# A change to a kernel

A Trainium2 kernel in raw Bass for eight cores. Each change is traced through the code before it is run; then its result is given, and at the end why.

## The inputs

From the reference program:

~~~python
kernel_name = 'mk_recurrent_d2_jaxref_r8_a1a90c'
~~~

The reference program's inputs, by name, type and shape, before any split over the cores:

~~~text
L0_attn_x: float32 [4, 1024, 128]
L0_attn_g1: float32 [128]
L0_attn_b1: float32 [128]
L0_attn_Wqkv_a: float32 [128, 384]
L0_attn_bqkv_a: float32 [384]
L0_attn_Wp_a: float32 [128, 128]
L0_attn_bp_a: float32 [128]
L0_attn_Wqkv_s: float32 [128, 384]
L0_attn_bqkv_s: float32 [384]
L0_attn_Wo_s: float32 [128, 128]
L0_attn_bo_s: float32 [128]
L0_attn_Wo: float32 [128, 128]
L0_attn_bo: float32 [128]
L0_attn_gm: float32 [128]
L0_attn_bm: float32 [128]
L0_attn_W1: float32 [128, 512]
L0_attn_b1m: float32 [512]
L0_attn_W2: float32 [512, 128]
L0_attn_b2m: float32 [128]
L0_ffn_W_fc: float32 [512, 128]
L0_ffn_ln_w: float32 [512]
L0_ffn_ln_b: float32 [512]
L0_ffn_W_proj: float32 [128, 512]
L1_attn_wq: float32 [1024, 128]
L1_attn_wk: float32 [1024, 128]
L1_attn_wv: float32 [1024, 128]
L1_attn_wo: float32 [128, 1024]
L1_ffn_w_gate: float32 [352, 128]
L1_ffn_w_up: float32 [352, 128]
L1_ffn_w_down: float32 [128, 352]
~~~

## The kernel

This version passes the check below. Parts that the changes do not touch are left out, as marked.

~~~python
from contextlib import ExitStack
import numpy as np
import concourse.bass as bass
from concourse import mybir
F32 = mybir.dt.float32
F32R = mybir.dt.float32r
BF16 = mybir.dt.bfloat16
I32 = mybir.dt.int32
ALU = mybir.AluOpType
ACT = mybir.ActivationFunctionType
X = mybir.AxisListType.X
NB, L, C = 1, 1024, 128
NCORES, NSEQ = 8, 4
P = 128
T = L // P
H0, E0 = 16, 8
GH = 4
HH = 2 * GH
H1, E1 = 16, 64
FF, FB = 512, 4
# ... lines 21 to 26 left out
C_ID, C_KLE, C_JGT, C_BLK, C_CAUS, C_SELA, C_SELB, C_HM, C_HMS, C_H4, C_PICK = (
    0, 128, 256, 384, 512, 768, 896, 1024, 1032, 1040, 1044)
C_N = 1046
# ... lines 30 to 36 left out
JOBS = (
# ... lines 38 to 41 left out
    + [("xnT", "v", 1), ("v0", "v", 3), ("v1", "v", 2),
# ... lines 43 to 60 left out
    def __init__(self, sem, per_seq, before=0):
        self.sem, self.per_seq, self.before = sem, per_seq, before
# ... lines 63 to 109 left out
def program(nc, x, head_w, wv_t, wo_t, wtab, vtab, rtab, ctab, w_gate, w_up, w_down, out):
    with ExitStack() as ctx:
# ... lines 112 to 115 left out
        def sig(name, per_seq, before=0):
            return Signal(sem(name), per_seq, before)
        cst = sb("cst", [P, C_N])
        vec = sb("vec", [P, V_N])
        row = sb("row", [P, R_N])
        ident = cst[:, C_ID:C_ID + P]
        hmask = cst[:, C_HM:C_HM + HH]
        hmask_s = cst[:, C_HMS:C_HMS + HH]
        gmask = cst[:, C_H4:C_H4 + GH]
        ident_b = sb("ident_b", [P, P], BF16)
        causal_b = sb("causal_b", [P, 2 * P], BF16)
        sel = [cst[:, C_SELA:C_SELA + P], cst[:, C_SELB:C_SELB + P]]
# ... lines 128 to 143 left out
        hst = sb("hst", [P, 5, T])
        xnT = sb("xnT", [P, L])
# ... lines 146 to 154 left out
        wstage = ((xn[:, :, :].rearrange("p t c -> p (t c)"), slice(0, T * C)), (wdn_rest[:, :], slice(T * C, WN)))
# ... lines 156 to 158 left out
        probs = sb("probs", [P, 12 * 512])
        quarter = [probs[:, k * 512:(k + 1) * 512].rearrange("p (j r) -> p j r", j=GH) for k in range(12)]
        am = quarter[0:8]
        pr = quarter[0:3]
        whole = quarter[3:9]
        sum_flat = sumT[:, :].rearrange("p (k j r) -> p k j r", k=2, j=GH)
        own_p = quarter[9:12] + [sum_flat[:, k, :, :] for k in range(2)]
        nmx = sb("nmx", [P, 4, GH])
# ... lines 167 to 179 left out
        qfm = [w[:, k * GH:(k + 1) * GH, :] for k in range(2) for w in (x1, s0, gate)]
        with ExitStack() as layer0:
# ... lines 182 to 184 left out
            wfc = wts[:, W_FC:W_FC + FF]
# ... lines 186 to 192 left out
            hid = big0[:, :].rearrange("p (t n) -> p t n", t=T)
# ... lines 194 to 196 left out
            rdenT, qf, kf, z0, z1, z2, z3, zfree, ktok_, state_ = (work[:, k * L:(k + 1) * L] for k in range(10))
# ... lines 198 to 205 left out
            own_p = own_p + [linT[:, 0:GH * P].rearrange("p (j r) -> p j r", j=GH)]
# ... lines 207 to 237 left out
        def bank(n):
            return pair[n // 2][:, n % 2, :]
        def jflat(name):
            where = JOBS[JOB[name]][2]
            return bank(int(where[1])) if isinstance(where, str) else flat(where)
# ... lines 243 to 250 left out
        tern_ready = sem("ternary_ready")
# ... lines 252 to 273 left out
        win_exp = sig("win_exp", 32)
        win_tr = sig("win_tr", 32)
        win_w = sig("win_probsT", 32)
        win_own = sig("win_own_masked", 32)
# ... lines 278 to 288 left out
        qfm_ready = sig("qfm_ready", T)
        win_pv = sig("win_pv", T)
        win_whole_used = sig("win_probsT_used", T)
        win_out = sig("win_out", T)
        lin_a = sig("lin_a", 32)
        lin_am = sig("lin_masked_by_vector", 24)
        lin_raw = sig("lin_copied", T)
        lin_own = sig("lin_masked_by_gpsimd", T)
        lin_padded = sig("lin_values_padded", T)
        lin_pv = sig("lin_pv", T)
# ... lines 299 to 302 left out
        rdl_full = sig("lin_rden_transposed", 2)
        rdl_out = sig("lin_rdenT_ready", 2)
        lin_out = sig("lin_out", T)
        fc_full = sig("fc_filled", T)
        fc_gelu = sig("fc_gelu", T)
# ... lines 308 to 352 left out
        def drained(eng, b, name):
            k = JOB[name]
            eng.wait_ge(*(by_v if JOBS[k][1] == "v" else by_a)(b, drained_count(k)))
        def pad_window(ap, h):
            at = 24 + 32 * h - 8 * (h % GH)
# ... lines 358 to 363 left out
        def ring_bank(*use):
            return bank(RING_BANKS[RING_AT[use] % 3])
# ... lines 366 to 391 left out
        def _(sp):
# ... lines 393 to 400 left out
            drained(sp, 0, "QT3")
            sp.dma_start(hw[:, :, :, :], head_w).then_inc(hw_in, 16)
            sp.wait_ge(xb_ready.sem, 1)
            drained(sp, 0, "xnT")
# ... lines 405 to 413 left out
        def _(pool):
# ... lines 415 to 426 left out
            def rstd_half(k, a):
                at = slice(4 * a, 4 * a + 4)
# ... lines 429 to 436 left out
            for k, w in enumerate((W_FC, W_PROJ)):
# ... lines 438 to 442 left out
                pool.tensor_tensor(m, above, below, ALU.subtract).then_inc(tern_ready, 1)
            for b in range(NB):
                pool.wait_ge(row_in, 16)
                drained(pool, b, "xaT")
                pool.tensor_tensor(xa[:, :, :], xn[:, :, :], row[:, R_BO:R_BO + C].unsqueeze(1)
                                   .broadcast_to([P, T, C]), ALU.add).then_inc(xb_ready.sem, 1)
                def mask_queries(n):
                    if n == 0:
                        pool.wait_ge(*feat(b, 2))
                    if n >= 6:
                        pool.wait_ge(*lin_a(b, 4 * (n - 5)))
                    pool.tensor_tensor(qfm[n % 6], qf[:, n * P:(n + 1) * P].unsqueeze(1).broadcast_to([P, GH, P]),
                                       gmask.unsqueeze(2).broadcast_to([P, GH, P]), ALU.mult)\
                        .then_inc(qfm_ready.sem, 1)
                def pad_values(n):
                    if n == 0:
                        drained(pool, b, "v1")
                    if n >= 2:
                        pool.wait_ge(*win_pv(b, n - 1))
# ... lines 462 to 466 left out
                def win_mask(u):
                    pool.wait_ge(*win_w(b, u + 1))
                    if u == 0:
                        pool.wait_ge(tern_ready, 2)
                    if u >= 6:
                        pool.wait_ge(*win_pv(b, (u - 6) // 4 + 1))
                    pool.tensor_tensor(own_p[u % 6], whole[u % 6],
                                       cst[:, C_KLE:C_KLE + P].unsqueeze(1).broadcast_to([P, GH, P]), ALU.mult)\
                        .then_inc(win_own.sem, 1)
# ... lines 476 to 483 left out
                def lin_values(n):
                    if n < 5:
                        pool.wait_ge(*win_pv(b, T - 1 if n < 2 else T))
                    else:
                        pool.wait_ge(*lin_pv(b, n - 4))
                    pool.tensor_copy(pad_heads(lin_pad[n % 5]), val[:, n, C:2 * C].rearrange("p (h e) -> p h e", e=E0))\
                        .then_inc(lin_padded.sem, 1)
                def lin_mask(n):
                    pool.wait_ge(*lin_raw(b, n + 1))
                    to = am[(4 * n + 3) % 8]
                    pool.tensor_tensor(to, to, cst[:, C_KLE:C_KLE + P].unsqueeze(1).broadcast_to([P, GH, P]), ALU.mult)\
                        .then_inc(lin_own.sem, 1)
                pad_values(0)
                for n in range(T):
# ... lines 498 to 505 left out
                    elif n == 6:
# ... lines 507 to 514 left out
                for n in range(T):
# ... lines 516 to 522 left out
                    if n == 5:
                        rstd(b, 2, hst[:, 4, :], hst[:, 3, :])
                for a in range(2):
                    rstd_half(3 + a, a)
                pick = [cst[:, C_PICK + k:C_PICK + k + 1] for k in range(2)]
# ... lines 528 to 538 left out
                def fp4_step(part, n):
# ... lines 540 to 549 left out
                    elif n == 1:
                        flink(pool.tensor_tensor(b3(fs_), b3(fs_), scale(0), ALU.mult))
                    elif n == 2:
                        flink(pool.tensor_scalar(fy_, fa_, 0.25, None, ALU.is_gt))
                    elif n < FP4_STEPS - 1:
# ... lines 555 to 557 left out
                        elif op == "add":
                            flink(pool.tensor_tensor(fz0[:, 0:size], fz0[:, 0:size], fz1[:, 0:size], ALU.add))
                        elif op == "sum":
                            flink(pool.tensor_tensor(fy_, fy_, fz0[:, 0:size], ALU.add))
                        elif op == "step":
# ... lines 563 to 582 left out
        def _(act):
            act.dma_start(vec[:, :], vtab).then_inc(vec_in, 16)
            act.dma_start(cst[:, :], ctab).then_inc(cst_in, 16)
# ... lines 586 to 589 left out
            for dst, src, n in ((ident_b, C_ID, P), (causal_b, C_CAUS, 2 * P)):
                act.activation(dst[:, :], cst[:, src:src + n], ACT.Copy).then_inc(set_a, 1)
# ... lines 592 to 594 left out
            for k, reps_of in enumerate(((0, 1), (2, 3), (0, 2), (1, 3))):
                to = pick_rep[:, k, :, :].rearrange("p t (g r e) -> p t g r e", r=4, e=E0)
                for rep in reps_of:
                    act.activation(to[:, :, :, rep, :], id4, ACT.Copy).then_inc(reps, 1)
            for k, w in enumerate((W_FC, W_PROJ)):
                act.activation(gate[:, 4 * k:4 * k + 4, :].rearrange("p t c -> p (t c)"), wts[:, w:w + FF], ACT.Abs,
                               accum_out=rsum[:, k:k + 1]).then_inc(abs_sums, 1)
            act.wait_ge(set_v, 5)
            for b in range(NB):
# ... lines 604 to 610 left out
                    act.activation(neg_part[:, :], jflat(job), ACT.Relu, bias=minus_bias, scale=-scale)\
                       .then_inc(feat_neg.sem, 1)
                    act.activation(pos_part[:, :], jflat(job), ACT.Relu, bias=bias, scale=scale).then_inc(by_a.sem, 1)
                    act.wait_ge(*feat_neg(b, 1 if job == "ks" else 2))
                    act.activation(neg_part[:, :], neg_part[:, :], ACT.Exp, scale=-1.0).then_inc(feat_exp.sem, 1)
                def split_hi_part(name, hi, bias):
                    full(name)
                    act.activation(hi[:, :], jflat(name), ACT.Identity, bias=bias).then_inc(split_hi.sem, 1)
                def copy_rep(name, dst):
                    full(name)
                    act.activation(dst[:, :], jflat(name), ACT.Copy).then_inc(by_a.sem, 1)
                split_hi_part("ka", ka_hi, vec[:, V_BKA:V_BKA + 1])
                split_hi_part("qa", qa_hi, bqa_s[:, 0:1])
                features("ks", z2, z3, vec[:, V_BKS:V_BKS + 1], bks_neg[:, 0:1], 1.0)
                copy_rep("KT0", KT[0])
                copy_rep("KT2", KT[2])
                features("qs", z0, z1, bqs_s[:, 0:1], bqs_neg[:, 0:1], WIN_SCALE)
                copy_rep("QT0", QT[0])
                copy_rep("QT2", QT[2])
                def win_whole(u):
                    act.wait_ge(*win_tr(b, u + 1))
                    if u >= 6:
                        act.wait_ge(*win_whole_used(b, (u - 6) // 4 + 1))
                        act.wait_ge(*win_own(b, u - 5))
                    act.activation(whole[u % 6].rearrange("p j r -> p (j r)"), bank(6), ACT.Copy).then_inc(win_w.sem, 1)
                def win_exps(u):
                    act.wait_ge(*win_max(b, u + 1))
                    if u >= 3:
                        act.wait_ge(*win_tr(b, u - 2))
                    S = pair[u % 3][:, :, :].rearrange("p a n -> p (a n)").rearrange("p (j k) -> p j k", j=GH)
                    for j in range(GH):
                        ins = act.activation(pr[u % 3][:, j, :], S[:, j, P:2 * P], ACT.Exp, bias=nmx[:, u % 4, j:j + 1])
                    ins.then_inc(win_exp.sem, 1)
                win_exps(0)
                win_exps(1)
                for n in range(T):
                    for k in range(4):
                        win_whole(4 * n + k)
                        if 4 * n + 2 + k < 4 * T:
                            win_exps(4 * n + 2 + k)
                    if n in (1, 2):
# ... lines 652 to 666 stand in the diff
                    ins = act.activation(h_sq[t], hid[:, t, :], ACT.Square, bias=hst[:, 1, t:t + 1],
                                         accum_out=hst[:, 2, t:t + 1])
                    if t == T - 1:
                        ins.then_inc(hid_sq.sem, 1)
                def hidden_norm(t):
                    act.activation(hid[:, t, :], hid[:, t, :], ACT.Identity, bias=hst[:, 0, t:t + 1],
                                   scale=hst[:, 4, t:t + 1]).then_inc(hid_norm_a.sem, 1)
                def drain_sumT(a):
# ... lines 675 to 686 stand in the diff
                            hidden_squares(t)
                    if n == 6:
                        act.wait_ge(*hid_shift(b, 1))
                        hidden_norm(0)
                    if n == 7:
                        drain_sumT(0)
                        for t in range(1, 4):
                            hidden_norm(t)
                def drain_fT(f, a):
                    full(f"fT_{f}{a}")
                    act.activation(hidT[:, f, a * 512:(a + 1) * 512], jflat(f"fT_{f}{a}"), ACT.Identity,
                                   bias=vec[:, V_LNB + f:V_LNB + f + 1],
                                   scale=vec[:, V_LNW + f:V_LNW + f + 1]).then_inc(by_a.sem, 1)
                def ln_squares(k, src):
                    act.wait_ge(*ln_mean(b, k + 1))
                    for t in range(4 * (k % 2), 4 * (k % 2) + 4):
                        ins = act.activation(tmp[:, t, :], src[:, t, :], ACT.Square, bias=st[:, 1, t:t + 1],
                                             accum_out=st[:, 6, t:t + 1])
                    ins.then_inc(ln_sq.sem, 1)
                drain_sumT(1)
                ln_squares(0, s0)
                for f in range(FB):
                    drain_fT(f, 0)
                ln_squares(1, s0)
                for f in range(FB):
                    drain_fT(f, 1)
                act.wait_ge(wstage_in, 16 * 6)
                for dst, func in ((fa, ACT.Abs), (fs, ACT.Sign)):
                    for src, at in wstage:
                        ins = act.activation(dst[:, at], src, func)
                    ins.then_inc(fp4_abs, 1)
                for a in range(2):
                    full(f"ffn{a}")
                    act.activation(gate[:, 4 * a:4 * a + 4, :], jtiles(f"ffn{a}"), ACT.Silu).then_inc(by_a.sem, 1)
                for a in range(2):
                    full(f"hT{a}")
                    act.activation(xaT[:, a * 512:(a + 1) * 512], jflat(f"hT{a}"), ACT.Identity,
                                   bias=vec[:, V_BM:V_BM + 1], scale=vec[:, V_GM:V_GM + 1]).then_inc(by_a.sem, 1)
                for a in range(2):
                    for f in range(FB):
                        full(f"w1_{f}{a}")
                        act.activation(h1T[:, f, a * 512:(a + 1) * 512], jflat(f"w1_{f}{a}"), ACT.Gelu,
                                       bias=vec[:, V_B1M + f:V_B1M + f + 1]).then_inc(by_a.sem, 1)
                def weights_part(n):
                    act.wait_ge(g_full, n + 1)
                    act.activation(wqkT[:, n // 2, 4 * (n % 2):4 * (n % 2) + 4, :].rearrange("p h c -> p (h c)"),
                                   bank((1, 2, 6, 7)[n]), ACT.Copy).then_inc(g_ready, 1)
                def drain_x1T(a):
                    full(f"x1T{a}")
                    act.activation(xnT[:, a * 512:(a + 1) * 512], jflat(f"x1T{a}"), ACT.Copy).then_inc(by_a.sem, 1)
# ... lines 737 to 745 left out
                act.activation(xqT, bank(6), ACT.Copy).then_inc(xq_ready, 1)
                def k_hi_part(i, a):
                    act.wait_ge(k_full, k_count(i, a))
                    act.activation(kT_hi[i % 2][:, a * 512:(a + 1) * 512], ring_bank("k", i, a), ACT.Copy)\
                       .then_inc(k_hi, 1)
                def q_hi_part(i):
                    act.wait_ge(q_full, i + 1)
                    act.activation(qT_hi[i % 2][:, :], ring_bank("q", i), ACT.Copy, scale=L1_SCALE).then_inc(q_hi, 1)
                def exp(i, n, h):
                    j = SLOTS[n]
                    act.wait_ge(s_max, (i * TQ + n) * 2 + h + 1)
                    act.activation(pb[2 * (i % 2) + h][:, P_AT[j]:P_AT[j] + WIDTH[j]], scores_of(j, h), ACT.Exp,
                                   bias=nm1[:, i % 2, h, j:j + 1], accum_out=dn1[:, i % 2, h, j:j + 1]).then_inc(s_exp, 1)
                def pt_part(p, g):
# ... lines 760 to 763 left out
                    act.activation(pt[n % NPT][0], ring_bank("t", p, g, 0), ACT.Copy).then_inc(t_a, 1)
                def v_part(m):
                    act.wait_ge(v_full, m + 1)
                    act.activation(vall[m // T][:, m % T, :, :].rearrange("p h e -> p (h e)"), ring_bank("v", m), ACT.Copy)\
                       .then_inc(v_by_a, 1)
                def rdenT_part(p):
# ... lines 770 to 772 left out
                    act.activation(rdT, ring_bank("rd", p), ACT.Copy).then_inc(rT_ready, 1)
# ... lines 774 to 783 left out
                def ffn_part(name):
# ... lines 785 to 788 left out
                    if name == "xqT":
                        act.activation(xaT[:, 0:TQ * P], src, ACT.Copy).then_inc(x_by_a, 1)
                    elif name[0] == "w":
                        k = int(name[1])
                        n = min(P, FI - k * P)
                        for a in range(2):
                            act.activation(wgT[:, a, k * P:k * P + n], src[:, a * P:a * P + n], ACT.Copy)
                        act.activation(wdT[0:n, k, :], src[0:n, 2 * P:3 * P], ACT.Copy).then_inc(x_by_a, 1)
                    elif name == "down":
                        act.activation(gate[:, 0:TQ, :], src.rearrange("p (t c) -> p t c", t=TQ), ACT.Silu).then_inc(x_by_a, 1)
                    elif name[0] == "g":
# ... lines 800 to 802 left out
                    else:
                        k = int(name[3])
                        n = min(P, FI - k * P)
                        act.activation(hqT[k][0:n, :], src[0:n, :], ACT.Copy).then_inc(x_by_a, 1)
# ... lines 807 to 857 left out
        def _(dve):
# ... lines 859 to 861 left out
            def bcm(ap, n):
                return ap.unsqueeze(1).broadcast_to([P, n, ap.shape[1]])
# ... lines 864 to 918 left out
            slink(dve.tensor_scalar(half[:, 0:2], bank(7)[:, 0:2], 1.0 / (FF * C), 1e-6, ALU.mult, ALU.add))
# ... lines 920 to 923 left out
            for b in range(NB):
# ... lines 925 to 940 left out
                    dve.scalar_tensor_tensor(ff[:, :], ee[:, :], 0.0001, pos_part[:, :], ALU.add, ALU.add)\
                       .then_inc(feat.sem, 1)
                split_lo_part(1, "ka", ka_lo, ka_hi, vec[:, V_BKA:V_BKA + 1])
                split_lo_part(2, "qa", qa_lo, qa_hi, bqa_s[:, 0:1])
                copy_rep("KT1", KT[1])
                copy_rep("KT3", KT[3])
                feature(1, z3, z2, kf)
                copy_rep("QT1", QT[1])
                copy_rep("QT3", QT[3])
                full("xnT")
                dve.tensor_copy(xnT[:, :], jflat("xnT")).then_inc(by_v.sem, 1)
                feature(2, z1, z0, qf)
                dve.wait_ge(row_in, 16)
                for k in range(2):
                    full(f"v{k}")
                    dve.tensor_tensor(val[:, 4 * k:4 * k + 4, :],
                                      jflat(f"v{k}").rearrange("p (t n) -> p t n", n=2 * C),
                                      bcm(row[:, R_BV:R_BV + 2 * C], 4), ALU.add).then_inc(by_v.sem, 1)
                def win_merge(u):
                    dve.wait_ge(*win_scores(b, u + 1))
                    S = pair[u % 3][:, :, :].rearrange("p a n -> p (a n)").rearrange("p (j k) -> p j k", j=GH)
                    before = S[:, :, 0:P] if u >= 4 else bcm(neg[:, :], GH)
                    own[0] += 1
                    dve.copy_predicated(S[:, :, P:2 * P], bcm(cst[:, C_JGT:C_JGT + P].bitcast(I32), GH), before)\
                       .then_inc(v_own, 1)
                    return own[0]
                def win_maxima(u, merged):
                    dve.wait_ge(v_own, setup_steps + merged)
                    S = pair[u % 3][:, :, :].rearrange("p a n -> p (a n)").rearrange("p (j k) -> p j k", j=GH)
                    dve.tensor_reduce(nmx[:, u % 4, :], S[:, :, P:2 * P], X, ALU.max, negate=True)\
                       .then_inc(win_max.sem, 1)
                def win_norm(n):
                    dve.wait_ge(*win_pv(b, n + 1))
                    link(dve.reciprocal(rden_w[:, :], bank(7)[:, P:2 * P]))
                    dve.tensor_tensor(winT[:, n * P:(n + 1) * P], bank(7)[:, 0:P], rden_w[:, :], ALU.mult)\
                       .then_inc(win_out.sem, 1)
                def kv_evac(k):
                    dve.wait_ge(*kv_full(b, k + 1))
                    m = 4 - k
                    dve.tensor_tensor(tmp[:, 4 * k:4 * k + m, :], bank(6)[:, 0:m * P].rearrange("p (t c) -> p t c", t=m),
# ... lines 981 to 991 stand in the diff
                        dve.tensor_tensor_scan(z0[:, :], kf[:, :], kf[:, :], 0.0, ALU.add, ALU.bypass)\
                           .then_inc(scan_out.sem, 1)
                    if n in (3, 4):
                        kv_evac(n - 3)
                    if n == 5:
                        dve.wait_ge(*den_full(b, 1))
# ... lines 998 to 1011 stand in the diff
                    if n == 0:
# ... lines 1013 to 1019 stand in the diff
                        lin_norm(n - 1)
                    if n == 2:
                        dve.wait_ge(wstage_in, 16 * 6)
                        fp4_scales(link, 0, xn[:, :, :], wdn_rest[:, :].unsqueeze(1))
                    if 1 <= n < 5:
                        at = slice(2 * n - 2, 2 * n)
                        dve.wait_ge(*fc_gelu(b, 2 * n))
                        dve.tensor_scalar(hst[:, 1, at], hst[:, 0, at], -1.0 / FF, None, ALU.mult)\
                           .then_inc(hid_mean.sem, 1)
                    if n == 5:
                        dve.wait_ge(*hid_sq(b, 1))
                        dve.tensor_scalar(hst[:, 3, :], hst[:, 2, :], 1.0 / FF, LN_EPS, ALU.mult, ALU.add)\
                           .then_inc(stat_in.sem, 1)
                    if n == 6:
                        dve.wait_ge(*rstd_out(b, 3))
                        dve.tensor_tensor(hst[:, 0, :], hst[:, 1, :], hst[:, 4, :], ALU.mult).then_inc(hid_shift.sem, 1)
                def half_of(a):
                    return slice(4 * a, 4 * a + 4)
                def ln_mean_part(src, a):
                    at = half_of(a)
                    link(dve.tensor_reduce(st[:, 0, at], src[:, at, :], X, ALU.add))
                    dve.tensor_scalar(st[:, 1, at], st[:, 0, at], -1.0 / C, None, ALU.mult).then_inc(ln_mean.sem, 1)
                def ln_var_part(k, a):
                    at = half_of(a)
                    dve.wait_ge(*ln_sq(b, k + 1))
                    dve.tensor_scalar(st[:, 2, at], st[:, 6, at], 1.0 / C, LN_EPS, ALU.mult, ALU.add)\
                       .then_inc(stat_in.sem, 1)
                def ln_norm_part(k, dst, src, a):
                    dve.wait_ge(*rstd_out(b, 4 + k))
                    for t in range(4 * a, 4 * a + 4):
                        ins = dve.tensor_scalar(dst[:, t, :], src[:, t, :], st[:, 1, t:t + 1], st[:, 3, t:t + 1],
                                                ALU.add, ALU.mult)
                    ins.then_inc(xn_ready.sem, 1)
                def mixed_part(a):
                    at = half_of(a)
                    full(f"mixed{a}")
                    dve.tensor_tensor(s0[:, at, :], jtiles(f"mixed{a}"), xa[:, at, :], ALU.add).then_inc(by_v.sem, 1)
                    drained(dve, b, f"mixed{a}")
                    ln_mean_part(s0, a)
                def gated_part(a):
                    at = half_of(a)
                    drained(dve, b, f"ffn{a}")
                    link(dve.tensor_tensor(tmp[:, at, :], s0[:, at, :], gate[:, at, :], ALU.mult))
                    link(dve.tensor_tensor(s0[:, at, :], tmp[:, at, :], xs[:, at, :], ALU.add))
                def mlp_part(a):
# ... lines 1065 to 1067 left out
                    drained(dve, b, f"mlp{a}")
                    link(dve.tensor_tensor(x1[:, at, :], tmp[:, at, :], s0[:, at, :], ALU.add))
                    ln_mean_part(x1, a)
                for t in range(4, T):
                    dve.tensor_scalar(hid[:, t, :], hid[:, t, :], hst[:, 1, t:t + 1], hst[:, 4, t:t + 1],
# ... lines 1073 to 1081 left out
                link(dve.tensor_tensor(s0[:, :, :], s0[:, :, :], bcm(row[:, R_B2:R_B2 + C], T), ALU.add))
# ... lines 1083 to 1091 left out
                def k_lo_part(i, a):
                    dve.wait_ge(k_hi, k_count(i, a))
                    at = slice(a * 512, (a + 1) * 512)
# ... lines 1095 to 1117 left out
                def out_part(p):
# ... lines 1119 to 1122 left out
                    dve.tensor_tensor(oT[p % 4], bank(6), rdT, ALU.mult).then_inc(o_ready, 1)
# ... lines 1124 to 1199 left out
        def _(pe):
            def mm(o, lhsT, rhs, start=True, stop=True, **kw):
                return pe.matmul(o, lhsT, rhs, start=start, stop=stop, **kw)
# ... lines 1203 to 1205 left out
            mm(bank(7)[:, 0:2], ones[:, :], rsum[:, :]).then_inc(set_pe, 1)
            for b in range(NB):
                def begin(name):
                    for k in before_on_banks(JOB[name]):
                        drained(pe, b, JOBS[k][0])
# ... lines 1211 to 1217 left out
                def wide(name, lhsT, rhs):
                    begin(name)
                    for a in range(2):
                        ins = mm(jflat(name)[:, a * 512:(a + 1) * 512], lhsT, rhs[:, a * 512:(a + 1) * 512])
# ... lines 1222 to 1224 left out
                drained(pe, b, "xaT")
                pe.wait_ge(qkv_in, 16)
                def replicate(name, t, k, hi, lo):
                    begin(name)
                    for a in range(2):
                        at = slice(a * 512, (a + 1) * 512)
                        mm(jflat(name)[:, at], pick_rep[:, k, t, :], hi[:, at], stop=False)
                        ins = mm(jflat(name)[:, at], pick_rep[:, k + 1, t, :], lo[:, at], start=False)
# ... lines 1233 to 1237 left out
                wide("ks", wts[:, W_QKVS + C:W_QKVS + 2 * C], xaT)
                pe.wait_ge(reps, 8)
                drained(pe, b, "ka")
                for t in range(4):
                    replicate(f"KT{t}", t, 2, ka_hi, ka_lo)
                wide("qs", wts[:, W_QKVS:W_QKVS + C], xaT)
                drained(pe, b, "qa")
                for t in range(4):
                    replicate(f"QT{t}", t, 0, qa_hi, qa_lo)
                transpose_tiles("xnT", xn)
                for k in range(2):
                    begin(f"v{k}")
                    for t in range(4 * k, 4 * k + 4):
                        for a, w in enumerate((W_QKVA, W_QKVS)):
                            at = (t % 4) * 2 * C + a * C
                            ins = mm(jflat(f"v{k}")[:, at:at + C], xaT[:, t * P:(t + 1) * P],
                                     wts[:, w + 2 * C:w + 3 * C])
                    end(ins)
                def win_qk(u):
                    n, g = u // 4, u % 4
                    if u < 3:
                        drained(pe, b, ("QT3", "xnT", "v1")[u])
                        if u == 0:
                            drained(pe, b, "QT2")
                    else:
                        pe.wait_ge(*win_exp(b, u - 2))
                    S = pair[u % 3][:, :, :].rearrange("p a n -> p (a n)").rearrange("p (j k) -> p j k", j=GH)
                    lo = (n - 1) * P if n else 0
                    rows = slice(32 * g, 32 * g + 32)
                    for j in range(GH):
                        ins = mm(S[:, j, (0 if n else P):2 * P], QT[j][rows, n * P:(n + 1) * P], KT[j][rows, lo:(n + 1) * P])
                    ins.then_inc(win_scores.sem, 1)
                def win_transpose(u):
                    pe.wait_ge(*win_exp(b, u + 1))
                    n = u // 4
                    if u == 0:
                        drained(pe, b, "v0")
                    elif u % 4 == 0 and n in (2, 3):
                        pe.wait_ge(*ktok_out(b, n - 1))
                    elif u % 4 == 0 and n in (4, 5):
# ... lines 1278 to 1285 stand in the diff
                        ins = pe.transpose(bank(6)[:, j * P:(j + 1) * P], pr[u % 3][:, j, :], ident)
                    ins.then_inc(win_tr.sem, 1)
                def win_sum(n, at, values, probs_of, first, last):
                    for j in range(GH):
                        for g in range(4):
                            ins = mm(bank(7)[32 * g:32 * g + 32, at:at + P], values(GH * g + j),
                                     probs_of[(4 * n + g) % 6][:, j, :], start=first and j == 0,
                                     stop=last and j == GH - 1, skip_group_check=True)
                    return ins
                def win_before(n):
                    pe.wait_ge(*win_w(b, 4 * n + 4))
                    pe.wait_ge(*v_padded(b, 2 * n + 1))
                    if n:
                        pe.wait_ge(*win_out(b, n))
                        win_sum(n, 0, lambda h: pad_window(v_pad[:, (n - 1) % 3, :], h), whole, True, False)
                def win_weights(n):
                    win_sum(n, P, lambda h: ones_pad[:, 24 - 8 * (h % GH):56 - 8 * (h % GH)], whole, n == 0, False)\
                        .then_inc(win_whole_used.sem, 1)
                def win_own_values(n):
                    pe.wait_ge(*win_own(b, 4 * n + 4))
# ... lines 1306 to 1321 stand in the diff
                        pe.wait_ge(*feat(b, 1))
                        for t in range(4 * (n - 1), 4 * n):
                            ins = pe.transpose(bank(6)[:, t % 4 * P:(t % 4 + 1) * P], kf[:, t * P:(t + 1) * P], ident)
                        ins.then_inc(ktok_full.sem, 1)
                    else:
                        pe.wait_ge(*ktok_out(b, 2))
# ... lines 1328 to 1333 stand in the diff
                    if n < T:
                        win_qk(4 * n + 2)
                        win_qk(4 * n + 3)
                        win_transpose(4 * n)
                    if n:
                        win_before(n - 1)
                    if n < T:
                        win_transpose(4 * n + 1)
                    if n + 1 < T:
                        win_qk(4 * n + 4)
                    if n:
                        win_weights(n - 1)
                    if n < T:
                        win_transpose(4 * n + 2)
                    if n + 1 < T:
                        win_qk(4 * n + 5)
                    if n:
# ... lines 1351 to 1370 stand in the diff
                        pe.wait_ge(*rdl_out(b, 2))
                    elif n == 1:
                        pe.wait_ge(*win_out(b, T))
                    else:
                        pe.wait_ge(*lin_out(b, n - 1))
                    if n:
                        pe.wait_ge(*state_step(b, n))
                        mm(o[:, 0:P], state[:, n, :], qf[:, n * P:(n + 1) * P], stop=False, skip_group_check=True)
                    pe.wait_ge(*lin_padded(b, n + 1))
                    pe.wait_ge(*lin_am(b, 3 * n + 3))
                    pe.wait_ge(*lin_own(b, n + 1))
                    for j in range(GH):
                        for g in range(4):
                            ins = mm(o[32 * g:32 * g + 32, 0:P], pad_window(lin_pad[n % 5], GH * g + j),
# ... lines 1385 to 1397 stand in the diff
                    at = slice(a * 512, (a + 1) * 512)
# ... lines 1399 to 1408 stand in the diff
                        pe.wait_ge(*fc_gelu(b, T))
                        projected(0)
                def mixed(a):
                    begin(f"mixed{a}")
                    drained(pe, b, f"sumT{a}")
                    for t in range(4 * a, 4 * a + 4):
                        ins = mm(jtiles(f"mixed{a}")[:, t % 4, :], sumT[:, t * P:(t + 1) * P], wts[:, W_O:W_O + C])
                    end(ins)
                def transpose_hidden(f, a):
                    begin(f"fT_{f}{a}")
                    pe.wait_ge(*(hid_norm_v if a else hid_norm_a)(b, 4))
                    for t in range(4 * a, 4 * a + 4):
                        ins = pe.transpose(jtiles(f"fT_{f}{a}")[:, t % 4, :], hid[:, t, f * P:(f + 1) * P], ident)
                    end(ins)
                def hidden_out(a):
                    begin(f"ffn{a}")
                    drained(pe, b, f"fT_3{a}")
                    for t in range(4 * a, 4 * a + 4):
                        for f in range(FB):
                            ins = mm(jtiles(f"ffn{a}")[:, t % 4, :], hidT[:, f, t * P:(t + 1) * P], wproj[:, f, :],
                                     start=(f == 0), stop=(f == FB - 1))
                    end(ins)
                def transpose_half(name, a, src, normed):
                    begin(f"{name}{a}")
                    pe.wait_ge(*xn_ready(b, normed))
                    for t in range(4 * a, 4 * a + 4):
                        ins = pe.transpose(jtiles(f"{name}{a}")[:, t % 4, :], src[:, t, :], ident)
                    end(ins)
                def mlp_in(f, a):
                    begin(f"w1_{f}{a}")
                    drained(pe, b, f"hT{a}")
                    end(mm(jflat(f"w1_{f}{a}"), wts[:, W_1 + f * P:W_1 + (f + 1) * P], xaT[:, a * 512:(a + 1) * 512]))
                def mlp_out(a):
                    begin(f"mlp{a}")
                    drained(pe, b, f"w1_3{a}")
                    for t in range(4 * a, 4 * a + 4):
                        for f in range(FB):
                            ins = mm(jtiles(f"mlp{a}")[:, t % 4, :], h1T[:, f, t * P:(t + 1) * P],
                                     wts[:, W_2 + f * P:W_2 + (f + 1) * P], start=(f == 0), stop=(f == FB - 1))
                    end(ins)
                mixed(0)
# ... lines 1450 to 1467 left out
                for n, at in enumerate((1, 2, 6, 7)):
                    for k in range(4):
                        at_p = 4 * (n % 2) + k
                        ins = pe.transpose(bank(at)[:, k * P:(k + 1) * P], hw[:, at_p, n // 2, :], ident)
                    ins.then_inc(g_full, 1)
                def take(*use):
                    at = RING_AT[use]
                    if at < 3:
                        drained(pe, b, f"x1T{min(at, 1)}")
# ... lines 1477 to 1480 left out
                def proj_k(i, a):
                    mm(take("k", i, a), wqkT[:, 1, i, :], xnT[:, a * 512:(a + 1) * 512]).then_inc(k_full, 1)
                def proj_q(i):
                    mm(take("q", i), wqkT[:, 0, i, :], xqT).then_inc(q_full, 1)
                def scores(i, *slots):
                    k = i % 2
                    for n in slots:
# ... lines 1488 to 1496 left out
                        y = slice(j * P, (j + 1) * P)
                        for at in range(0, w, 512):
                            to = min(w, at + 512)
                            for m, (q_part, k_part) in enumerate(((qT_hi, kT_hi), (qT_hi, kT_lo), (qT_lo, kT_hi))):
                                for h in range(2):
                                    rows = slice(E1 * h, E1 * h + E1)
                                    mm(scores_of(j, h)[:, at:to], q_part[k][rows, y], k_part[k][rows, at:to],
                                       start=(m == 0), stop=(m == 2), skip_group_check=True)
                        for h in range(2):
                            mm(scores_of(j, h)[:, w - 2 * P:w], ident_b[:, :], causal_b[:, :], start=False,
                               skip_group_check=True).then_inc(s_full, 1)
                def project_v(m):
# ... lines 1509 to 1511 left out
                    for k in range(2):
                        ins = mm(o[:, k * 256:(k + 1) * 256], xnT[:, t * P:(t + 1) * P],
# ... lines 1514 to 1532 left out
                def pv(p, g):
# ... lines 1534 to 1541 left out
                    for k, (kb, j0) in enumerate(GROUPS[g]):
                        to = at + (TQ - j0) * P
                        for h in range(2):
                            ins = mm(bank(6)[E1 * h:E1 * h + E1, j0 * P:TQ * P],
# ... lines 1546 to 1549 left out
                def project_out(half, *pairs):
                    o = ring_bank("out", half)
                    for p in pairs:
                        pe.wait_ge(o_ready, p + 1)
                        for t in range(TQ):
                            ins = mm(o[:, t * C:(t + 1) * C], oT[p % 4][:, t * P:(t + 1) * P], wo[:, p, :],
# ... lines 1556 to 1558 left out
                def ffn(name):
                    o = take("x", name)
                    if name == "down":
                        pe.wait_ge(x_by_a, X_BY_A.index("hqT2") + 1)
                        for t in range(TQ):
                            for k in range(3):
                                n = min(P, FI - k * P)
                                ins = mm(o[:, t * C:(t + 1) * C], hqT[k][0:n, t * P:(t + 1) * P], wdT[0:n, k, :],
                                         start=(k == 0), stop=(k == 2))
                    elif name == "xqT":
# ... lines 1569 to 1571 left out
                    elif name[0] == "w":
# ... lines 1573 to 1578 left out
                    elif name[0] in "gu":
# ... lines 1580 to 1582 left out
                        ins = mm(o[:, 0:FI], xaT[:, t * P:(t + 1) * P], wgT[:, "gu".index(name[0]), :])
# ... lines 1584 to 1590 left out
                def select_queries(*slots):
                    for j in slots:
                        for k in range(2):
                            ins = mm(bank(6)[:, j * P:(j + 1) * P], xn[:, 2 * j + k, :], sel[k], start=(k == 0), stop=(k == 1))
# ... lines 1595 to 1662 left out
def kernel(**inputs):
# ... lines 1664 to 1681 left out
    def ctab(half):
        first, second = one * (half == 0), one * (half == 1)
        tri, full = (f > p) * np.float32(NEG), np.full((P, P), np.float32(NEG))
        return np.concatenate([
# ... lines 1686 to 1689 left out
            (p % 32 // E0 == f[:, 0:GH]) * one, np.full((P, 1), first), np.full((P, 1), second)],
# ... lines 1691 to 1705 left out
~~~

## The check

Each version is built for the chip and then run in the instruction-level simulator with its race detector on. The run must end, and the outputs must be finite and agree with the reference within bounds. A version can fail by a data race, a semaphore race, a deadlock, NaN or inf, wrong values, a read of memory that it has not written, or a refusal by the build. The simulator fills memory that was never written with NaN and refuses most reads of bytes that still belong to an earlier tile. The race detector takes semaphore waits and drains, with what follows from them, as order. Queue order serves between TensorE's matmuls and transposes, except in the row-tile case below; on another engine it does not order a compute instruction's write after an earlier compute instruction's read, whatever the distance. It also counts as data races, when nothing orders them, two engines on one PSUM bank and 32-partition quadrant, reads included; two matmuls from different row tiles of one tiling mode into one bank and quadrant; and two Pool instructions in which different Q7 cores both read or both write the same 16 partitions, the cores being counted from each operand's start partition. A wait on an engine's compute instruction covers its earlier compute instructions. Most reads of SBUF or PSUM bytes last written under another tensor's name are refused, padding included.

## Change 1, to the kernel above

~~~diff
--- before.py
+++ after.py
@@ -652,15 +652,17 @@
                         act.wait_ge(*ktok_full(b, n))
                         act.activation(ktok[:, 4 * (n - 1):4 * n, :], bank(6).rearrange("p (t c) -> p t c", t=4), ACT.Copy)\
                            .then_inc(ktok_out.sem, 1)
-                    if n in (6, 7):
-                        act.wait_ge(*rdl_full(b, n - 5))
-                        act.activation(rdenT[:, (n - 6) * 512:(n - 5) * 512], bank(6), ACT.Copy).then_inc(rdl_out.sem, 1)
+                def lin_rden(k):
+                    act.wait_ge(*rdl_full(b, k + 1))
+                    act.activation(rdenT[:, k * 512:(k + 1) * 512], bank(6), ACT.Copy).then_inc(rdl_out.sem, 1)
+                lin_rden(0)
                 def lin_copy(n):
                     act.wait_ge(*lin_a(b, 4 * n + 4))
                     if n >= 2:
                         act.wait_ge(*lin_pv(b, n - 1))
                     elif n == 0:
-                        act.wait_ge(*win_pv(b, T))
+                        act.wait_ge(*win_whole_used(b, T))
+                        act.wait_ge(*win_own(b, 4 * T))
                     act.activation(am[(4 * n + 3) % 8].rearrange("p j r -> p (j r)"), bank(3), ACT.Copy)\
                        .then_inc(lin_raw.sem, 1)
                 def hidden_squares(t):
@@ -675,12 +677,19 @@
                     full(f"sumT{a}")
                     act.activation(sumT[:, a * 512:(a + 1) * 512], jflat(f"sumT{a}"), ACT.Identity, bias=bsum[:, 0:1])\
                        .then_inc(by_a.sem, 1)
+                def hidden_gelu(t):
+                    act.wait_ge(*fc_full(b, t + 1))
+                    act.activation(hid[:, t, :], bank(4 + t % 2), ACT.Gelu, accum_out=hst[:, 0, t:t + 1])\
+                       .then_inc(fc_gelu.sem, 1)
+                hidden_gelu(0)
+                hidden_gelu(1)
                 for n in range(T):
                     lin_copy(n)
-                    for t in range(2 * n, min(2 * n + 2, T)):
-                        act.wait_ge(*fc_full(b, t + 1))
-                        act.activation(hid[:, t, :], bank(4 + t % 2), ACT.Gelu, accum_out=hst[:, 0, t:t + 1])\
-                           .then_inc(fc_gelu.sem, 1)
+                    if n == 0:
+                        lin_rden(1)
+                    if 1 <= n < 4:
+                        hidden_gelu(2 * n)
+                        hidden_gelu(2 * n + 1)
                     if 1 <= n < 5:
                         act.wait_ge(*hid_mean(b, n))
                         for t in range(2 * n - 2, 2 * n):
@@ -981,11 +990,25 @@
                                       bcm(cst[:, C_BLK:C_BLK + P], m), ALU.mult).then_inc(kv_out.sem, 1)
                 def win_rows(u):
                     win_maxima(u, win_merge(u))
+                def lin_evac(n, g):
+                    dve.wait_ge(*lin_a(b, 4 * n + g + 1))
+                    if n >= 2:
+                        dve.wait_ge(*lin_pv(b, n - 1))
+                    elif n:
+                        dve.wait_ge(*win_whole_used(b, T))
+                        dve.wait_ge(*win_own(b, 4 * T))
+                    else:
+                        dve.wait_ge(*win_tr(b, 4 * T))
+                    dve.tensor_tensor(am[(4 * n + g) % 8], bank(g).rearrange("p (j r) -> p j r", j=GH),
+                                      bcm(cst[:, C_KLE:C_KLE + P], GH), ALU.mult).then_inc(lin_am.sem, 1)
                 win_rows(0)
                 win_rows(1)
                 for n in range(T + 1):
                     for u in range(4 * n + 2, min(4 * n + 6, 4 * T)):
                         win_rows(u)
+                    if n == T:
+                        for g in range(3):
+                            lin_evac(0, g)
                     if n:
                         win_norm(n - 1)
                     if n == 3:
@@ -998,14 +1021,6 @@
                         dve.tensor_scalar(z1[:, 0:P], bank(6)[:, 0:P], 1e-6, None, ALU.add).then_inc(den_out.sem, 1)
                         dve.wait_ge(*den_out(b, 1))
                         dve.reciprocal(z1[:, P:2 * P], z1[:, 0:P]).then_inc(den_rec.sem, 1)
-                def lin_evac(n, g):
-                    dve.wait_ge(*lin_a(b, 4 * n + g + 1))
-                    if n >= 2:
-                        dve.wait_ge(*lin_pv(b, n - 1))
-                    elif n == 0:
-                        dve.wait_ge(*win_pv(b, T))
-                    dve.tensor_tensor(am[(4 * n + g) % 8], bank(g).rearrange("p (j r) -> p j r", j=GH),
-                                      bcm(cst[:, C_KLE:C_KLE + P], GH), ALU.mult).then_inc(lin_am.sem, 1)
                 def lin_norm(n):
                     at = slice(n * P, (n + 1) * P)
                     dve.wait_ge(*lin_pv(b, n + 1))
@@ -1013,7 +1028,7 @@
                         dve.wait_ge(*rdl_out(b, 2))
                     dve.tensor_tensor(linT[:, at], bank(6 + n % 2)[:, 0:P], rdenT[:, at], ALU.mult).then_inc(lin_out.sem, 1)
                 for n in range(T + 1):
-                    if n < T:
+                    if 1 <= n < T:
                         for g in range(3):
                             lin_evac(n, g)
                     if n:
@@ -1278,8 +1293,6 @@
                         pe.wait_ge(*kv_out(b, n - 3))
                     elif u % 4 == 0 and n == 6:
                         pe.wait_ge(*den_out(b, 1))
-                    elif u % 4 == 0 and n == 7:
-                        pe.wait_ge(*rdl_out(b, 1))
                     else:
                         pe.wait_ge(*win_w(b, u))
                     for j in range(GH):
@@ -1306,16 +1319,16 @@
                     v = vd_pad[:, n % 2, :] if n else v_pad[:, 0, :]
                     win_sum(n, 0, lambda h: pad_window(v, h), own_p, False, True).then_inc(win_pv.sem, 1)
                 def key_products(n):
-                    pe.wait_ge(*win_w(b, 4 * n + 4))
+                    pe.wait_ge(*(rdl_out(b, 1) if n == T else win_w(b, 4 * n + 4)))
                     if n == 5:
                         pe.wait_ge(*den_in(b, 1))
                         heads = cst[:, C_BLK:C_BLK + P].rearrange("p (h e) -> p h e", e=E0)[:, :, 0]
                         for t in range(T):
                             ins = mm(bank(6)[:, t * H0:(t + 1) * H0], z2[:, t * P:(t + 1) * P], heads)
                         ins.then_inc(den_full.sem, 1)
-                    elif n in (6, 7):
+                    elif n in (7, 8):
                         pe.wait_ge(*den_wide(b, 1))
-                        for t in range(4 * (n - 6), 4 * (n - 5)):
+                        for t in range(4 * (n - 7), 4 * (n - 6)):
                             ins = pe.transpose(bank(6)[:, t % 4 * P:(t % 4 + 1) * P], z3[:, t * P:(t + 1) * P], ident)
                         ins.then_inc(rdl_full.sem, 1)
                     elif n in (1, 2):
@@ -1328,6 +1341,25 @@
                         for t in range(4 * (n - 3), min(T - 1, 4 * (n - 2))):
                             ins = mm(bank(6)[:, t % 4 * P:(t % 4 + 1) * P], ktok[:, t, :], val[:, t, C:2 * C])
                         ins.then_inc(kv_full.sem, 1)
+                def lin_products(n):
+                    pe.wait_ge(*qfm_ready(b, n + 1))
+                    if n == 0:
+                        pe.wait_ge(*win_exp(b, 4 * T))
+                    for g in range(4):
+                        if n and g < 3:
+                            pe.wait_ge(*lin_am(b, 3 * (n - 1) + g + 1))
+                        elif n:
+                            pe.wait_ge(*lin_raw(b, n))
+                        rows = slice(32 * g, 32 * g + 32)
+                        mm(bank(g), kf[rows, n * P:(n + 1) * P],
+                           qfm[n % 6][rows, :, :].rearrange("p j r -> p (j r)")).then_inc(lin_a.sem, 1)
+                def hidden(t):
+                    if t >= 2:
+                        pe.wait_ge(*fc_gelu(b, t - 1))
+                    elif t == 0:
+                        pe.wait_ge(tern_ready, 2)
+                        drained(pe, b, "xnT")
+                    mm(bank(4 + t % 2), xnT[:, t * P:(t + 1) * P], wfc).then_inc(fc_full.sem, 1)
                 win_qk(0)
                 win_qk(1)
                 for n in range(T + 1):
@@ -1351,20 +1383,13 @@
                         win_own_values(n - 1)
                     if n < T:
                         win_transpose(4 * n + 3)
-                    if 1 <= n < T:
+                    if n in (1, 2, 3, 4, 5, 7):
                         key_products(n)
-                def lin_products(n):
-                    pe.wait_ge(*qfm_ready(b, n + 1))
-                    if n == 0:
-                        pe.wait_ge(*win_exp(b, 4 * T))
-                    for g in range(4):
-                        if n and g < 3:
-                            pe.wait_ge(*lin_am(b, 3 * (n - 1) + g + 1))
-                        elif n:
-                            pe.wait_ge(*lin_raw(b, n))
-                        rows = slice(32 * g, 32 * g + 32)
-                        mm(bank(g), kf[rows, n * P:(n + 1) * P],
-                           qfm[n % 6][rows, :, :].rearrange("p j r -> p (j r)")).then_inc(lin_a.sem, 1)
+                    if n == T - 1:
+                        hidden(0)
+                        hidden(1)
+                        lin_products(0)
+                key_products(T)
                 def lin_values(n):
                     o = bank(6 + n % 2)
                     if n == 0:
@@ -1385,13 +1410,6 @@
                                      am[(4 * n + g) % 8][:, j, :], start=(n == 0 and j == 0), stop=(j == GH - 1),
                                      skip_group_check=True)
                     ins.then_inc(lin_pv.sem, 1)
-                def hidden(t):
-                    if t >= 2:
-                        pe.wait_ge(*fc_gelu(b, t - 1))
-                    elif t == 0:
-                        pe.wait_ge(tern_ready, 2)
-                        drained(pe, b, "xnT")
-                    mm(bank(4 + t % 2), xnT[:, t * P:(t + 1) * P], wfc).then_inc(fc_full.sem, 1)
                 def projected(a):
                     begin(f"sumT{a}")
                     pe.wait_ge(*lin_out(b, 4 * a + 4))
@@ -1399,10 +1417,11 @@
                     mm(jflat(f"sumT{a}"), wts[:, W_PA:W_PA + C], winT[:, at], stop=False)
                     end(mm(jflat(f"sumT{a}"), wts[:, W_OS:W_OS + C], linT[:, at], start=False))
                 for n in range(T + 1):
-                    if n < T:
+                    if 1 <= n < T:
                         lin_products(n)
                     for t in range(2 * n, min(2 * n + 2, T)):
-                        hidden(t)
+                        if n:
+                            hidden(t)
                     if n:
                         lin_values(n - 1)
                     if n == 6:
~~~

### Trace

1. Hunks in order.
- ACT: the in-loop `rdl_full`/`rdl_out` block for n 6, 7 becomes `lin_rden(k)` (bank 6 to `rdenT`); `lin_rden(0)` follows the window loop.
- ACT: `lin_copy(0)` swaps `win_pv(T)` for `win_whole_used(T)` and `win_own(32)`.
- ACT: `hidden_gelu` is split out; tiles 0, 1 run before `lin_copy(0)`, `lin_rden(1)` after it, and pairs 2..7 run at n=1..3.
- DVE: `lin_evac` moves up; `lin_evac(0, 0..2)` runs at n=T before `win_norm(7)`, waiting on `win_tr(32)`; n=1 gets the two new waits; the second loop skips n=0.
- PE: `win_transpose(28)` loses `rdl_out(1)`; the `rdenT` transposes move from `key_products` 6, 7 to 7, 8; `hidden(0)`, `hidden(1)`, `lin_products(0)` move to the end of n=7; `key_products(T)` follows the loop; the second loop starts both products at n=1.

2. Bank 6 on PE. Trip n=5 ends with the denominator in bank 6; u=24 waits on `den_out(b, 1)`. Trip n=6 now calls no `key_products`, so the last user before u=28 is `win_whole(27)`. Does the removed wait matter? The else branch gives `win_w(b, 28)`, which is that copy. `key_products(7)` waits on `win_w(b, 32)`, so `win_whole(31)` has read bank 6; then four transposes of `z3` and `rdl_full`=1. `key_products(8)` waits on `rdl_out(b, 1)`, the ACT copy by `lin_rden(0)`. `lin_values(0)` writes bank 6 after `rdl_out(b, 2)`. Each reuse has its reader's count. The tile ranges are 4*(n-7)..4*(n-6): 0..3 and 4..7, so `rdenT` is filled whole.

3. Banks 4 and 5. `hidden(0)` has no wait on the scores. The last window unit on pair 2 (u%3=2) is u=29; its merge and maxima precede its exp through `win_max`. PE earlier ran `win_transpose(31)`, which waits on `win_exp(b, 32)`, covering exp 29. `hidden(2)` waits on `fc_gelu(1)` and `hidden(3)` on `fc_gelu(2)`; later tiles follow the same rule. `xnT` and `wfc` have `drained(pe, b, "xnT")` and `tern_ready` 2 on the t=0 call, still the first.

4. Banks 0..3. `lin_products(0)` waits on `win_exp(b, 4 * T)`=32, so units 30 (banks 0, 1) and 31 (banks 2, 3) have been read. Row tile g goes to bank g, so no two row tiles meet in one bank; the Trainium skill's PSUM page makes collision a matter of bank × quadrant. DVE reads bank g only after `lin_a` g+1, and PE rewrites it in `lin_products(1)` after `lin_am(g+1)`; bank 3 is guarded by `lin_raw(1)`. `kf` was already awaited by `feat(b, 1)` in `key_products(1)`, and `qfm` by `qfm_ready` 1.

5. Are the early SBUF writes into `probs` ordered?
- `lin_evac(0, g)` writes `am[0..2]`, quarters 0..2, which are `pr[0..2]`. Readers of `pr` are the PE transposes only; `win_tr(32)` covers all of them and, through `win_exp`, the ACT writes. `whole` starts at quarter 3.
- `lin_copy(0)` writes `am[3]`, quarter 3, `whole[0]`. Unit 30 (30%6=0) used it; readers are `win_before(7)`, `win_weights(7)` and Pool `win_mask(30)`. `win_whole_used(8)` is put on the last `win_weights` matmul, which follows `win_before(7)` on PE, and `win_own(32)` covers Pool.
- `lin_evac(1)` writes quarters 4..6, `whole[1..3]`: the same two waits. `lin_copy(1)` writes quarter 7, `whole[4]`, behind `lin_copy(0)`'s waits on ACT.
- Trip 2 writes quarters 0..3 again, after `lin_pv(1)`. Own-side operands `own_p` are quarters 9..11, `sumT` and `linT`, none of them in `am`.

6. What else did the dropped `win_pv(T)` protect? On DVE, `win_norm(7)` still waits on `win_pv(8)` before anything but `lin_evac(0)`. `linT` (an `own_p` slot) is first written by DVE in `lin_norm(0)`, after `lin_pv(1)`. On ACT, `lin_rden(1)` waits on `rdl_full(2)`, issued by PE after `win_own_values(7)`, so every ACT write from `lin_copy(1)` on is behind the window's PE reads. `h_sq` writes are thereby also behind the late `z3` transposes.

7. The exposed writes are `hidden_gelu(0)` and `(1)` into `hid`, a view of `big0`. Reads then still open include `whole`, `v_pad`, `ones_pad`, `own_p`, `vd_pad`, `z3`, `val`, `kf` and `qfm`. `whole` is in `probs`, and `z3` is a `work` slice. `val` is read by Pool in the linear phase beside `hid` writes in the passing code too, so sharing would already have collided. The allocation lines for the padded values and for whatever else uses `big0` are left out. Query and key replicas, if there, are last read by `win_qk(31)`, complete before `win_exp(32)`, which ACT produced itself. No printed line shows an overlap.

8. Could the moved PE waits deadlock? At PE n=7: `win_qk(30)`, `win_qk(31)`, transposes 28..31 with `win_own_values(6)` between, then `key_products(7)`. It needs `win_w(32)`: `win_whole(31)` needs `win_whole_used(7)`, given at this same trip earlier, and `win_own(26)`, whose mask 25 needs `win_pv(5)`. It also needs `den_wide(1)`, from a Pool step fed by DVE's n=5 work. Neither needs later PE work in the printed lines.
`lin_products(0)` needs `qfm_ready(1)`. Pool's call site for `mask_queries(0)` is left out; the function itself waits only on `feat(b, 2)`. A placement behind a wait for `win_pv(8)` would block, but nothing printed says so.

9. Continue: `lin_evac(0)` on DVE needs `lin_a` 1..3, then `win_norm(7)` needs `win_pv(8)`. PE `win_before(7)` needs `win_out(7)`, from `win_norm(6)`, which precedes `lin_evac(0)`. ACT: `lin_rden(0)`, gelu 0, 1, then `lin_copy(0)` needs `win_whole_used(8)`, which PE reaches without ACT beyond `win_w(32)`. `key_products(8)` needs `rdl_out(1)`, already possible. PE then reaches `lin_products(1)` with `lin_am` 1..3 and `lin_raw(1)`, both available. `hidden(3)` needs gelu 1; `lin_values(0)` needs `rdl_out(2)`, before `lin_copy(1)` on ACT. No ring.

10. Trip 2: `hidden(4)` needs `fc_gelu(3)`, which ACT issues after `lin_copy(1)`, whose `lin_a(8)` comes from PE trip 1. ACT's `hid_mean(1)` comes from DVE trip 1 after `lin_norm(0)`. Last pair: `hidden_gelu(6)`, `(7)` at n=3, ending at 8 gelus; PE issues hidden 6, 7 at its n=3. `lin_am` totals 3+21=24, as declared; `rdl_full` and `rdl_out` total 2.

11. Accumulation flags: `win_sum` groups live in bank 7 only. The inserted matmuls go to banks 0..5 and the transposes to bank 6, so no written bits of the open bank 7 group are cleared.

12. Weighing: no fault appears in the printed lines. The riskiest accesses are `lin_copy(0)` over `whole[0]` while the window's last sum still runs, closed by `act.wait_ge(*win_own(b, 4 * T))` with `win_whole_used`, and the early `hid` writes, whose aliases are not fully visible. The forecast is that the check passes; the residue is an unseen alias of `big0` or the Pool call order.

Verdict before the run: it passes the check (chance of passing: 82 in 100).

### Result

The version passed the check. It also gave the right result on a Trainium2 chip.

## Why change 1 passed

A near version failed with a data race:

~~~text
RaceCondition: Single-core race (core 0)
WRITE(probs) without proper synchronization with prior op READ(probs) which is Pool instruction #76, but this WRITE is only synchronized with Pool instructions through #72.
Prior Instruction I-221 :  PL TensorTensor wait:S[win_pv]>=7 out=[dt.float32@probs_set+4608:[[6144, 128], [1, 512]]] in=[dt.float32@probs_set+1536:[[6144, 128], [1, 512]], dt.float32@cst_set+128:[[1046, 128], [0, 4], [1, 128]]] op=AluOpType.mult  update:S[win_own_masked]++1
[cut]
~~~

From that version to this one:

~~~diff
--- before.py
+++ after.py
@@ -663,4 +663,5 @@
                     elif n == 0:
                         act.wait_ge(*win_whole_used(b, T))
+                        act.wait_ge(*win_own(b, 4 * T))
                     act.activation(am[(4 * n + 3) % 8].rearrange("p j r -> p (j r)"), bank(3), ACT.Copy)\
                        .then_inc(lin_raw.sem, 1)
@@ -996,4 +997,5 @@
                     elif n:
                         dve.wait_ge(*win_whole_used(b, T))
+                        dve.wait_ge(*win_own(b, 4 * T))
                     else:
                         dve.wait_ge(*win_tr(b, 4 * T))
~~~

The easiest place to break is `lin_copy(0)`. It writes `am[3]`, which is quarter 3 of `probs` and also `whole[0]`.

Unit 30 (30 % 6 = 0) was the last to use that quarter. It is read by PE in `win_before(7)` and `win_weights(7)`, and by Pool in `win_mask(30)`. Before the change, `win_pv(b, T)` covered all of them, because PE issues `win_own_values(7)` after its wait for `win_own` 32.

The new order issues `lin_products(0)` before that point, so `lin_a` 4 says nothing about the last masks. `win_whole_used` 8 covers only the PE readers, since `win_weights(7)` precedes `win_own_values(7)`. The mask is covered by `act.wait_ge(*win_own(b, 4 * T))`.

The near version lacks that line and the same wait in `lin_evac(1)`. Its message names a Pool multiply that waits for `win_pv` 7, reads offset 1536 (3 × 512, quarter 3) and writes 4608 (quarter 9, `own_p[0]`). That is `win_mask(30)`, as (30 − 6) // 4 + 1 = 7. The part of the message shown does not name the writer. Of the two places that the added lines change, `lin_evac(1)` writes quarters 4 to 6, behind `win_norm(7)`'s wait for `win_pv` 8, so the write into quarter 3 is that of `lin_copy(0)`.

The deciding rule comes from the check and the message: a write needs waits that cover every earlier reader on another engine.

The trace in hindsight. The forecast was right. Step 5 decided it: it names `win_mask(30)` as a reader of `whole[0]` and pairs `win_whole_used(8)` with `win_own(32)`. The near version's message confirms that reader.



Step 7 rested on left-out allocations of `big0`, and step 8 on the left-out Pool call site of `mask_queries(0)` and the steps behind `den_wide`. The pass in the simulator shows no collision and no deadlock there, and the right result on the chip agrees with it for that run.

To carry over. When a wait on a late completion is replaced by earlier ones so that a reused buffer can be written sooner, list every reader of the old contents on every engine and find a wait for each. Here the PE count did not cover the Pool mask.
